# A change to a kernel

A Trainium2 kernel in Tile. Each change is traced through the code before it is run; then its result is given, and at the end why.

## The inputs

The reference program's inputs, by name, type and shape:

~~~text
x: float32 [8, 100, 512]
ctx_1024: float32 [8, 722, 512]
L0_attn_Wi: float32 [512, 512]
L0_attn_bi: float32 [512]
L0_attn_Wg: float32 [512, 512]
L0_attn_bg: float32 [512]
L0_attn_Wo: float32 [512, 512]
L0_attn_bo: float32 [512]
L0_xattn_gamma_media: float32 [512]
L0_xattn_beta_media: float32 [512]
L0_xattn_gamma_lat: float32 [512]
L0_xattn_beta_lat: float32 [512]
L0_xattn_Wq: float32 [512, 1024]
L0_xattn_bq: float32 [1024]
L0_xattn_Wkv: float32 [512, 2048]
L0_xattn_bkv: float32 [2048]
L0_xattn_Wo: float32 [1024, 512]
L0_xattn_bo: float32 [512]
L0_ffn_Wr: float32 [512, 8]
L0_ffn_br: float32 [8]
L0_ffn_W1: float32 [8, 512, 2048]
L0_ffn_W2: float32 [8, 2048, 512]
~~~

## The kernel

This version passes the check below. Parts that the changes do not touch are left out, as marked.

~~~python
from contextlib import ExitStack, nullcontext
import concourse.bass as bass
import concourse.tile as tile
from concourse import mybir
from concourse.masks import make_identity
from concourse._compat import with_exitstack
F32 = mybir.dt.float32
FR = mybir.dt.float32r
F16 = mybir.dt.float16
I32 = mybir.dt.int32
U32 = mybir.dt.uint32
AF = mybir.ActivationFunctionType
# ... lines 13 to 16 left out
P = 128
B, TQ, D = 8, 100, 512
NT = B * TQ
KD = D // P
M = 722
S = M + TQ
# ... lines 23 to 25 left out
NE, FF = 8, 2048
EPS = 1e-5
# ... lines 28 to 30 left out
HALF = 384, 416
NTT = 7
GROUPS = (0, (128, 128)), (256, (128, 128)), (512, (128, 128, 32))
MANUAL = {mybir.EngineType.PE, mybir.EngineType.DVE, mybir.EngineType.Activation}
class Rows:
    def __init__(me, kern, u, j):
        me.kern, me.nc = kern, kern.nc
        me.u, me.j, me.n = u, j, GROUPS[u % 3][1][j]
        me.c = slice(j * P, j * P + me.n)
    def products(me):
# ... lines 41 to 53 left out
        me.s = sp.rearrange("p a c -> p (a c)")[:, :S]
        me.a = me.kern.ap.tile([P, 950], F32, tag="a", name=f"a{u}_{j}")
# ... lines 56 to 62 left out
        me.s = me.a[:, :S]
    def max(me):
        n = me.n
        me.mx = me.kern.small.tile([P, 1], F32, tag="mx", name="mx")[:n]
        me.sm = me.kern.small.tile([P, 1], F32, tag="sm", name="sm")[:n]
        me.nc.vector.tensor_reduce(me.mx, me.s[:n], AX.X, ALU.max)
        me.nc.vector.tensor_scalar(me.mx, me.mx, -SCALE, None, ALU.mult)
    def exp(me):
        me.nc.scalar.activation(me.a[:me.n, :S], me.s[:me.n], AF.Exp, bias=me.mx, scale=SCALE, accum_out=me.sm)
# ... lines 72 to 76 left out
    def turn(me):
        n = me.n
        me.t = {}
        for k0, k1 in ((0, 4), (4, 7)) if n == P else ((0, 7),):
            t = me.kern.tr(f"at{me.u}_{me.j}_{k0}")
            if n < P:
                t = t.rearrange("p k n -> p (k n)")[:, :NKT * n].rearrange("p (k n) -> p k n", n=n)
            for k in range(k0, k1):
                me.nc.tensor.transpose(t[:, k - k0, :n], me.a[:n, k * P:(k + 1) * P], me.kern.ident[:n, :n])
            me.t[k0] = t[:, :k1 - k0, :n]
    def high(me, k0, k1):
        me.nc.scalar.copy(me.at[0][:, k0:k1, me.c], me.t[k0])
    def low(me, k0, k1):
        me.nc.vector.tensor_tensor(me.at[1][:, k0:k1, me.c], me.t[k0], me.at[0][:, k0:k1, me.c].bitcast(F32), ALU.subtract)
# ... lines 91 to 96 stand in the diff
        nc = tc.nc
        self.const = ctx.enter_context(tc.tile_pool(name="const", bufs=1))
        self.dram = ctx.enter_context(tc.tile_pool(name="scratch", bufs=1, space=DRAM))
        self.ps = ctx.enter_context(tc.tile_pool(name="ps", bufs=2, space=PSUM))
        self.small = ctx.enter_context(tc.tile_pool(name="small", bufs=4))
        self.ident = self.const.tile([P, P], F32, name="ident")
        make_identity(nc, self.ident)
        self.nw = 0
        self.mhalf = self.const.tile([P, 8], F32, name="mhalf")
        nc.gpsimd.memset(self.mhalf, -0.5)
    def pools(self, st):
        return lambda n, bufs, side="left": st.enter_context(
            self.tc.tile_pool(name=n, bufs=bufs, side=side, reuse_waits="tile"))
    def big(self, name):
        return self.ps.tile([P, 2, 512], F32, tag="big", name=name)
    def acc(self, name):
        return self.ps.tile([P, 512], F32, tag="acc", name=name)
    def tr(self, name):
        return self.ps.tile([P, 4, P], F32, tag="tr", name=name)
    def split(self, hi, lo, src):
        self.nc.scalar.copy(hi, src)
        self.nc.vector.tensor_tensor(lo, src, hi.bitcast(F32), ALU.subtract)
    def mm3(self, out, pairs, late=False):
# ... lines 120 to 126 stand in the diff
            self.nc.tensor.matmul(out, a, b, start=(q == 0), stop=(q == 3 * n - 1))
    def rows_bcast(self, pool, src, n, parts, name):
        t = pool.tile([parts, n], F32, name=name)
        self.nc.sync.dma_start(t, src.rearrange("(o n) -> o n", o=1).to_broadcast([parts, n]))
        return t
    def rstd(self, out, var, n, parts):
        self.nc.vector.tensor_scalar(out, var, EPS, None, ALU.add)
        self.nc.gpsimd.tensor_tensor(out, out, self.mhalf[:parts, :n], ALU.pow)
    def stats(self, mv, src, parts):
# ... lines 136 to 163 stand in the diff
        return raw
    def weight_pair(self, splits, i, name):
        return [splits[i % len(splits)].tile([P, 4, 512], FR, tag=t, name=f"{name}_{t[1:]}") for t in ("whi", "wlo")]
    def phase_ab(self, cst):
        nc, tc, io = self.nc, self.tc, self.io
        self.x1d = self.dram.tile([B, TQ, D], F32, name="x1d")
        self.lnd = self.dram.tile([2, B, TQ, D], F32, name="lnd")
        self.lntd = self.dram.tile([2, B, P, KD, TQ], F32, name="lntd")
        self.qpd = [self.dram.tile([P, KD, 4, ROWS], F32, name=f"qpd{i}") for i in range(2)]
        with ExitStack() as st:
            pool = self.pools(st)
            one, t2, wp = pool("ab1", 1), pool("abt", 3), pool("abw", 3)
            a2s, ast = st.enter_context(ExitStack()), st.enter_context(ExitStack())
            a2 = self.pools(a2s)("a2", 2, "right")
            wa = self.pools(ast)("wa", 1, "right")
            def col(src, n, name):
# ... lines 180 to 222 stand in the diff
            gl = self.rows_bcast(one, io["gl"], D, TQ, "gl")
# ... lines 224 to 295 stand in the diff
                        pt = [self.acc(f"qp{hp}{dt}{hf}{j}") for j in range(2)]
                    else:
                        pt = self.big(f"qp{hp}{dt}{hf}")
                        pt = [pt[:, j, :] for j in range(2)]
                    stg = sp.tile([P, 4, 2, TQ], F32, tag="s", name=f"stg{hp}{dt}{hf}")
                    for j in range(2):
                        h = (2 * hp + j) % 4
                        self.mm3(pt[j][:, :400], [((w[0][:, h, d], w[1][:, h, d]), (q[0][:, j, c], q[1][:, j, c]))])
                    for j in range(2):
# ... lines 305 to 339 stand in the diff
            q_heads(0, 1)
# ... lines 341 to 346 stand in the diff
            self.prep(0, 1)
            q_keys(2, 0)
            self.prep(0, 2)
            q_keys(3, 0)
            self.prep(0, 3)
            q_heads(2, 1)
            self.prep(0, 4)
            q_heads(3, 1)
            self.prep(0, 5)
            raw = one.tile([P, KD, NT], F32, tag="T1", name="qraw0")
            self.load_queries(0, raw)
            self.load_queries(1)
            q_keys(1, 1)
            self.split_queries(0, one.tile([P, KD, NT], FR, tag="T0", name="q_0"), raw)
            self.first_rows = [Rows(self, 0, j) for j in range(2)]
            for r in self.first_rows:
                r.products()
# ... lines 364 to 366 left out
            q_keys(2, 1)
            q_keys(3, 1)
    def media(self, cst):
# ... lines 370 to 372 left out
        self.gm = self.rows_bcast(gb, self.io["gm"], D, P, "gm")
        self.bm = self.rows_bcast(gb, self.io["bm"], D, P, "bm")
        self.raws, self.xts, self.qs, self.qraws = {}, {}, {}, {}
    def load_rows(self, b):
        for kt in range(6):
            n = min(P, M - kt * P)
            self.raws[b, kt] = self.rawp.tile([P, D], F32, tag="raw", name=f"raw{b}_{kt}")
            self.nc.sync.dma_start(self.raws[b, kt][:n], self.io["ctx"][b, kt * P:kt * P + n, :])
    def load_latents(self, b):
        self.xts[b] = [(self.xtb if b % 2 else self.xta).tile([P, KD, S], FR, tag=f"xt{i}", name=f"xt{i}_{b}") for i in range(2)]
        for i in range(2):
            self.nc.sync.dma_start(self.xts[b][i][:, :, M:].bitcast(F32), self.lntd[i, b])
    def load(self, b):
        self.load_latents(b)
        self.load_rows(b)
    def load_queries(self, u, raw=None):
        r0, rows = GROUPS[u % 3]
        n = sum(rows)
        if raw is None:
            raw = self.qraws[u] = (self.qrp if u % 2 else self.qp).tile([P, KD, 288], F32, tag="qraw", bufs=1, name=f"qraw{u}")
        self.nc.sync.dma_start(raw[:, :, :n], self.qpd[u // 12][:, :, u // 3 % 4, r0:r0 + n])
    def split_queries(self, u, t, raw):
        n = sum(GROUPS[u % 3][1])
        self.nc.scalar.copy(t[:, :, :n], raw[:, :, :n])
        self.nc.vector.tensor_tensor(t[:, :, 320:576], raw[:, :, :256], t[:, :, :256].bitcast(F32), ALU.subtract)
# ... lines 398 to 414 stand in the diff
        with ExitStack() as st:
            pool = self.pools(st)
            self.xtb, self.qp, two, xnp, otp, one = pool("cxtb", 1), pool("cq", 2), pool("c2", 2), pool("cxn", 9), pool("cot", 2), pool("c1", 1)
            self.init_slots(one)
            raws, xts, xns = self.raws, self.xts, {}
            def keys(b, kt):
                if kt == 6:
                    n = S - 6 * P
                    t = xnp.tile([P, D], FR, tag="x6", bufs=2, name=f"x6_{b}")
                    nc.gpsimd.memset(t[32:64].bitcast(F32), 0.0)
                    for i in range(2):
                        nc.sync.dma_start(t[64 * i:64 * i + n].bitcast(F32), self.lnd[i, b, 6 * P - M:])
                    xns[b, kt] = t
                    return
                t = [xnp.tile([P, D], FR, tag=f"xn{i}", name=f"xn{i}_{b}_{kt}") for i in range(2)]
                xns[b, kt] = t
                n = min(P, M - kt * P)
                nc.scalar.copy(t[0][:n], raws[b, kt][:n])
                if kt == 5:
                    for i in range(2):
                        nc.sync.dma_start(t[i][n:].bitcast(F32), self.lnd[i, b, :P - n])
            def keys_low(b, kt):
                if kt < 6:
                    n = min(P, M - kt * P)
# ... lines 439 to 444 left out
            class Values:
                def __init__(me, u, at):
                    me.u, me.at, me.b, me.n = u, at, u // 3, sum(GROUPS[u % 3][1])
                    me.ot = otp.tile([P, KD, 288], F32, tag="ot", name=f"ot{u}")
                    me.o = {}
                def products(me, dt):
                    at, n = me.at, me.n
                    d = slice(dt * P, (dt + 1) * P)
                    o = me.o[dt] = self.acc(f"o{me.u}_{dt}")[:, :n]
                    for kt in range(6):
                        x = xns[me.b, kt]
                        nc.tensor.matmul(o, x[1][:, d], at[0][:, kt, :n], start=(kt == 0), stop=False)
                        nc.tensor.matmul(o, x[0][:, d], at[1][:, kt, :n], start=False, stop=False)
                        nc.tensor.matmul(o, x[0][:, d], at[0][:, kt, :n], start=False, stop=False)
                    x = xns[me.b, 6]
                    nc.tensor.matmul(o, x[:118, d], at[0][:118, 6, :n], start=False, stop=False)
                    nc.tensor.matmul(o, x[:54, d], at[1][:54, 6, :n], start=False, stop=True)
                def copy(me, dt):
                    (nc.scalar.copy if dt % 2 else nc.vector.tensor_copy)(me.ot[:, dt, :me.n], me.o[dt])
                    if dt == KD - 1 and me.u < 3 * B - 1:
                        me.store()
                def store(me):
                    r0, t0 = GROUPS[me.u % 3][0], me.b * TQ
                    cut = min(max(HALF[0] - t0, 0), TQ)
                    for half, a, z in ((0, 0, cut), (1, cut, TQ)):
# ... lines 470 to 478 left out
                        for h0, h1, q0, q1 in runs:
# ... lines 480 to 483 left out
                            else:
                                o = h0 * TQ - r0
                                src = me.ot[:, :, o:o + (h1 - h0) * TQ].rearrange("p k (h q) -> p k h q", q=TQ)
                                for k in range(KD):
                                    nc.sync.dma_start(dst[:, k], src[:, k, :, q0:q1])
            class Norms:
                def __init__(me, u):
                    b = u // 3 + 1
                    me.tiles = [(raws[b, kt], min(P, M - kt * P)) for kt in range(u % 3 * 2, u % 3 * 2 + 2)] if b < B else []
                def stats(me):
                    if not me.tiles:
                        return
                    me.mv = self.small.tile([P, 2, 2], F32, tag="mv2", name="mv2")
                    me.r = self.small.tile([P, 2], F32, tag="r2", name="r2")
                    st = self.small.tile([P, 2, 6], F32, tag="st2", name="st2")
                    n = min(n for x, n in me.tiles)
                    for i, (x, n) in enumerate(me.tiles):
                        nc.vector.bn_stats(st[:n, i, :], x[:n])
                    for i, (x, n) in enumerate(me.tiles):
                        nc.vector.bn_aggr(me.mv[:n, i, :], st[:n, i, :])
                    if n == P:
                        self.rstd(me.r, me.mv[:, :, 1], 2, P)
                    else:
                        for i, (x, n) in enumerate(me.tiles):
                            self.rstd(me.r[:n, i:i + 1], me.mv[:n, i, 1:2], 1, n)
                def center(me):
                    for i, (x, n) in enumerate(me.tiles):
                        nc.vector.scalar_tensor_tensor(x[:n], x[:n], me.mv[:n, i, 0:1], self.gm[:n], ALU.subtract, ALU.mult)
                def scale(me):
                    for i, (x, n) in enumerate(me.tiles):
                        nc.vector.scalar_tensor_tensor(x[:n], x[:n], me.r[:n, i:i + 1], self.bm[:n], ALU.mult, ALU.add)
# ... lines 515 to 521 stand in the diff
                    self.load_latents(b + 1)
                if (u + 1) % 3 == 0 and b + 2 < B:
                    self.load_rows(b + 2)
                self.fill_slots(u - 3)
                if u == 15:
                    self.load_consts()
                at = [two.tile([P, NKT, 288], FR, tag=f"at{i}", name=f"at{i}_{u}") for i in range(2)]
                r = [Rows(self, u, j) for j in range(len(GROUPS[u % 3][1]))] if u else self.first_rows
                for i in r:
                    i.at = at
                kts = ((0, 1, 2), (3, 4, 5, 6), ())[u % 3]
                if not u:
                    queries(1)
                    r[0].turn()
                    r[0].put(0, 4)
                    r[0].put(4, 7)
# ... lines 538 to 544 left out
                if u > 1:
                    norm.scale()
                    norm = Norms(u + 1)
# ... lines 548 to 588 left out
                if u == 1:
                    norm.scale()
                    norm = Norms(2)
# ... lines 592 to 625 left out
            norm = Norms(0)
# ... lines 627 to 629 left out
            with tc.manual_schedule(engines=MANUAL):
                for u in range(3 * B):
                    at, norm = unit(u, v, norm)
# ... lines 633 to 637 left out
    def load_consts(self):
        nc, io, c = self.nc, self.io, self.const
# ... lines 640 to 644 left out
    def init_slots(self, one):
        nc = self.nc
        W, NO = D + 4, 6
# ... lines 648 to 659 left out
    def phase_de(self):
        nc, tc, io = self.nc, self.tc, self.io
        NO, W = 6, D + 4
# ... lines 663 to 674 left out
            xs = one.tile([P, NTT, W], F32, name="xs")
            slot = one.tile([P, NTT], U32, name="slot")
# ... lines 677 to 682 left out
    def dense(self, wp, xs, slot, eo, nov, more):
        nc, tc, io = self.nc, self.tc, self.io
        W, NO, V = D + 4, 6, nc.vector
# ... lines 686 to 689 left out
            def load(i):
                half, h = i // H, i % H
                n = HALF[half]
                raws[half, h] = []
                for j in range(2):
                    t = orp.tile([P, 2, HALF[1]], F32, tag="oraw", name=f"oraw{half}{h}{j}")[:, :, :n]
                    self.before = nc.sync.dma_start(t, self.otd[half][:, 2 * j:2 * j + 2, h, :]).ins
                    raws[half, h].append(t)
            def weight(i, src, name):
                raw = wp[0][i % 2].tile([P, 4, 512], F32, tag="wraw", name=name + "_raw")
                nc.sync.dma_start(raw, src)
                hi = wp[1][i].tile([P, 4, 512], FR, tag="whi", name=name + "_hi")
# ... lines 702 to 788 left out
                mv = small.tile([P, 2], F32, tag="mv", name="mv")[:n]
# ... lines 790 to 792 left out
            def turn(t):
                n = rows(t)
                ps = self.tr(f"xr{t}")
                for k in range(KD):
                    nc.tensor.transpose(ps[:, k, :n], xs[:n, t, k * P:(k + 1) * P], self.ident[:n, :n])
                xrT[t] = two.tile([P, KD, P], F32, tag="xrT", bufs=1, name=f"xrT{t}")
                nc.scalar.copy(xrT[t][:, :, :n], ps[:, :, :n])
# ... lines 800 to 1019 left out
    def experts(self, wp, xs, slot, eo, nov):
        nc, tc, io = self.nc, self.tc, self.io
        W = D + 4
        with ExitStack() as st:
            pool = self.pools(st)
            two, three = pool("x2", 2), pool("x3", 3)
            raws, expert_of = {}, {}
            sp = [mybir.EngineType.SP]
            def load(j, end):
                for n in range(self.nw, min(j + 8, end)):
                    i, c = n // 8, n % 8
                    if i >= NE and i not in expert_of:
                        expert_of[i] = nc.values_load(eo[0:1, i - NE:i - NE + 1], engines=sp, min_val=0, max_val=NE - 1)
                    w = io["W1" if c < 4 else "W2"]
                    w = w[i] if i < NE else w[bass.ds(expert_of[i], 1)].rearrange("o d f -> (o d) f")
                    w = w[:, c * 512:(c + 1) * 512] if c < 4 else w[(c - 4) * 512:(c - 3) * 512, :]
                    raws[n] = self.weight_raw(wp[0], n, w.rearrange("(k p) f -> p k f", p=P), f"w{n}")
                    self.nw = n + 1
            splits = dict(enumerate(self.first[1]))
            def split(j, end):
                for n in range(self.ns, min(j + 1, end)):
                    load(n, end)
                    hi, lo = splits[n] = self.weight_pair(wp[1], n, f"w{n}")
                    raw = raws.pop(n)
                    self.split(hi, lo, raw)
                    self.ns = n + 1
            rows = {}
            over = two.tile([P, 6], U32, tag="over", bufs=1, name="over")
            def fetch(i):
                x = rows[i] = two.tile([P, W], F32, tag="xb", bufs=4, name=f"xb{i}")
                if i < NE:
                    nc.sync.dma_start(x, self.xsd[i * P:(i + 1) * P, :])
                else:
                    nc.gpsimd.indirect_dma_start(
                        out=x, out_offset=None, in_=self.xsd[:, :], in_offset=bass.IndirectOffsetOnAxis(ap=over[:, i - NE:i - NE + 1], axis=0),
                        bounds_check=(NE + 1 + NTT) * P - 1, oob_is_err=False)
            def normal(i):
                x, y = rows[i], self.bn.tile([P, D], F32, tag="bn", name=f"bn{i}")
                nc.scalar.activation(y, x[:, :D], AF.Identity, bias=x[:, D + 2:D + 3], scale=x[:, D + 3:])
# ... lines 1059 to 1071 stand in the diff
                    if c == 1:
                        finish()
                    if c == 2 and i == 0:
                        fetch(0)
                        fetch(1)
                    if c > 1 and 2 * i + c - 2 < NTT:
                        scatter_over(2 * i + c - 2)
                    if c == 0 and i == NE - 3:
# ... lines 1080 to 1083 left out
                    a = self.big(f"h{i}_{c}")[:, 0, :]
                    self.mm3(a, [((xT[0][:, k, :], xT[1][:, k, :]), (w[0][:, k, :], w[1][:, k, :])) for k in range(KD)], i == c == 0)
                    hs[c] = three.tile([P, 512], F32, tag="h", name=f"h{i}_{c}")
                    nc.scalar.activation(hs[c], a, AF.Gelu)
                    if c:
                        turn(c - 1)
                y = self.acc(f"y{i}")
                for c in range(4):
                    if c == (0 if i else 2) and nxt is not None:
                        xn = normal(nxt)
                    split(8 * i + c + 6, end)
# ... lines 1095 to 1101 left out
                    for k in range(4):
                        ah, al, bh, bl = hT[c][0][:, k, :], hT[c][1][:, k, :], w[0][:, k, :], w[1][:, k, :]
# ... lines 1104 to 1124 left out
            st = self.first[0]
            with tc.manual_schedule(engines=MANUAL | {mybir.EngineType.SP, mybir.EngineType.Pool}):
                for i in range(NE + 2):
                    st = block(i, st, i + 1 if i < NE + 1 else None, NE + 1)
# ... lines 1129 to 1143 left out
def kernel(**inputs):
# ... lines 1145 to 1163 left out
    arrays, io = {}, {}
    for name, v in host.items():
        v = np.ascontiguousarray(v)
        arrays["in_" + name] = v
        io[name] = nc.dram_tensor("in_" + name, v.shape, mybir.dt.from_np(v.dtype), kind="ExternalInput").ap()
    io["out"] = nc.dram_tensor("out", (NT, D), F32, kind="ExternalOutput").ap()
# ... lines 1170 to 1173 left out
~~~

## The check

Each version is built for the chip and then run in the instruction-level simulator with its race detector on. The run must end, and the outputs must be finite and agree with the reference within bounds. A version can fail by a data race, a semaphore race, a deadlock, NaN or inf, wrong values, a read of memory that it has not written, or a refusal by the build. The simulator fills memory that was never written with NaN and refuses most reads of bytes that still belong to an earlier tile. Tile gives a tile its slot at its first write; tiles of one tag take their slots in the order in which the code first writes them, while other ready work may be reordered; a deadlock over slots is found when the kernel is built. The race detector takes semaphore waits and drains, with what follows from them, as order. Queue order serves between TensorE's matmuls and transposes, except in the row-tile case below; on another engine it does not order a compute instruction's write after an earlier compute instruction's read, whatever the distance. It also counts as data races, when nothing orders them, two engines on one PSUM bank and 32-partition quadrant, reads included; two matmuls from different row tiles of one tiling mode into one bank and quadrant; and two Pool instructions in which different Q7 cores both read or both write the same 16 partitions, the cores being counted from each operand's start partition. A wait on an engine's compute instruction covers its earlier compute instructions. Most reads of SBUF or PSUM bytes last written under another tensor's name are refused, padding included.

## Change 1, to the kernel above

~~~diff
--- before.py
+++ after.py
@@ -91,6 +91,44 @@
     def put(me, k0, k1):
         me.high(k0, k1)
         me.low(k0, k1)
+class Norm:
+    def __init__(me, kern, x, n, twice=False):
+        me.kern, me.nc, me.x, me.n, me.twice = kern, kern.nc, x, n, twice
+    def stats(me):
+        me.st = me.kern.small.tile([P, 6], F32, tag="st", name="st")[:me.n]
+        me.nc.vector.bn_stats(me.st, me.x)
+    def rstd(me):
+        me.mv = me.kern.small.tile([P, 2], F32, tag="mv", name="mv")[:me.n]
+        me.r = me.kern.small.tile([P, 1], F32, tag="r", name="r")[:me.n]
+        me.nc.vector.bn_aggr(me.mv, me.st)
+        if me.twice:
+            me.nc.vector.tensor_scalar(me.r, me.mv[:, 1:2], 1.0 + EPS, EPS * EPS, ALU.mult, ALU.add)
+        else:
+            me.nc.vector.tensor_scalar(me.r, me.mv[:, 1:2], EPS, None, ALU.add)
+        me.nc.gpsimd.tensor_tensor(me.r, me.r, me.kern.mhalf[:me.n, :1], ALU.pow)
+    def plain(me):
+        me.nc.vector.tensor_scalar(me.x, me.x, me.mv[:, 0:1], me.r, ALU.subtract, ALU.mult)
+    def center(me, out, g):
+        me.out = out
+        me.nc.vector.scalar_tensor_tensor(out, me.x, me.mv[:, 0:1], g, ALU.subtract, ALU.mult)
+    def scale(me, b):
+        me.nc.vector.scalar_tensor_tensor(me.out, me.out, me.r, b, ALU.mult, ALU.add)
+class Turn:
+    def __init__(me, kern, hi, lo, src, parts, name):
+        me.kern, me.hi, me.lo, me.src, me.n, me.name = kern, hi, lo, src, parts, name
+    def turn(me):
+        t = me.kern.tr(me.name)
+        for k in range(KD):
+            me.kern.nc.tensor.transpose(t[:, k, :me.n], me.src[:, k * P:(k + 1) * P], me.kern.ident[:me.n, :me.n])
+        me.t = t[:, :, :me.n]
+    def high(me):
+        me.kern.nc.scalar.copy(me.hi, me.t)
+    def low(me):
+        me.kern.nc.vector.tensor_tensor(me.lo, me.t, me.hi.bitcast(F32), ALU.subtract)
+    def put(me):
+        me.turn()
+        me.high()
+        me.low()
 class Kern:
     def __init__(self, ctx, tc, io):
         self.tc, self.nc, self.io = tc, tc.nc, io
@@ -120,7 +158,7 @@
         n = len(pairs)
         todo = [(i, j) for i in range(n) for j in (0, 1, 2)]
         if late:
-            todo.sort(key=lambda p: p[1] == 0)
+            todo.sort(key=lambda p: -p[1])
         for q, (i, j) in enumerate(todo):
             (ah, al), (bh, bl) = pairs[i]
             a, b = ((al, bh), (ah, bl), (ah, bh))[j]
@@ -136,28 +174,6 @@
         st = self.small.tile([P, 6], F32, tag="st", name="st")
         self.nc.vector.bn_stats(st[:parts], src)
         self.nc.vector.bn_aggr(mv, st[:parts])
-    def norm(self, out, src, parts, act=False):
-        mv = self.small.tile([P, 2], F32, tag="mv", name="mv")[:parts]
-        r = self.small.tile([P, 1], F32, tag="r", name="r")[:parts]
-        self.stats(mv, src, parts)
-        self.rstd(r, mv[:, 1:2], 1, parts)
-        if act:
-            self.nc.vector.scalar_tensor_tensor(mv[:, 0:1], mv[:, 0:1], -1.0, r, ALU.mult, ALU.mult)
-            self.nc.scalar.activation(out, src, AF.Identity, bias=mv[:, 0:1], scale=r)
-        else:
-            self.nc.vector.tensor_scalar(out, src, mv[:, 0:1], r, ALU.subtract, ALU.mult)
-    def norm_affine(self, out, src, g, b, parts):
-        mv = self.small.tile([P, 2], F32, tag="mv", name="mv")[:parts]
-        r = self.small.tile([P, 1], F32, tag="r", name="r")[:parts]
-        self.stats(mv, src, parts)
-        self.rstd(r, mv[:, 1:2], 1, parts)
-        self.nc.vector.scalar_tensor_tensor(out, src, mv[:, 0:1], g, ALU.subtract, ALU.mult)
-        self.nc.vector.scalar_tensor_tensor(out, out, r, b, ALU.mult, ALU.add)
-    def transpose_split(self, hi, lo, src, parts, name):
-        t = self.tr(name)
-        for k in range(KD):
-            self.nc.tensor.transpose(t[:, k, :parts], src[:, k * P:(k + 1) * P], self.ident[:parts, :parts])
-        self.split(hi, lo, t[:, :, :parts])
     def weight_raw(self, raws, i, src, name):
         raw = raws[i % len(raws)].tile([P, 4, 512], F32, tag="wraw", name=name + "_raw")
         self.nc.sync.dma_start(raw, src)
@@ -180,43 +196,47 @@
                 t = one.tile([P, n], F32, name=name)
                 nc.scalar.dma_start(t, src.rearrange("(t p) -> p t", p=P), allow_slow_non_contiguous=True)
                 return t
+            class Weight:
+                def __init__(me, hi, lo, parts, name):
+                    me.hi, me.lo, me.raw = hi, lo, []
+                    for i, src in enumerate(parts):
+                        me.raw.append(wp.tile([P] + list(src.shape[1:]), F32, tag="wraw", name=f"{name}_raw{i}"))
+                        nc.sync.dma_start(me.raw[i], src)
+                def high(me, i):
+                    nc.scalar.copy(me.hi[i], me.raw[i])
+                def low(me, i, eng=nc.vector):
+                    eng.tensor_tensor(me.lo[i], me.raw[i], me.hi[i].bitcast(F32), ALU.subtract)
             def piece(w, et, name):
-                raw = wp.tile([P, KD, 256], F32, tag="wraw", name=name + "_raw")
-                nc.sync.dma_start(raw, io[w][:, et * 256:(et + 1) * 256].rearrange("(k p) e -> p k e", p=P))
                 t = [wa.tile([P, KD, 256], FR, name=f"{name}_{i}") for i in range(2)]
-                nc.scalar.copy(t[0], raw)
-                (nc.gpsimd if name == "wg0" else nc.vector).tensor_tensor(t[1], raw, t[0].bitcast(F32), ALU.subtract)
-                return t
+                return Weight([t[0]], [t[1]], [io[w][:, et * 256:(et + 1) * 256].rearrange("(k p) e -> p k e", p=P)], name)
             def weight(src, name):
                 hi = wp.tile([P, 4, 512], FR, tag="whi", name=name + "_hi")
                 lo = wp.tile([P, 4, 512], FR, tag="wlo", name=name + "_lo")
+                k = [slice(0, 2), slice(2, 4)]
+                w = Weight([hi[:, i, :] for i in k], [lo[:, i, :] for i in k], [src[:, i, :] for i in k], name)
+                w.all = hi, lo
+                return w
+            def split(w):
                 for i in range(2):
-                    raw = wp.tile([P, 2, 512], F32, tag="wraw", name=f"{name}_raw{i}")
-                    k = slice(2 * i, 2 * i + 2)
-                    nc.sync.dma_start(raw, src[:, k, :])
-                    self.split(hi[:, k, :], lo[:, k, :], raw)
-                return hi, lo
+                    w.high(i)
+                    w.low(i)
             xnT = [one.tile([P, KD, NT], FR, tag=f"T{i}", name=f"xnT{i}") for i in range(2)]
             def load_x(p):
-                x = a2.tile([TQ, 2, D], F32, tag="x", name=f"x{p}")
+                x = a2.tile([TQ, 2, D], F32, tag="x", bufs=3, name=f"x{p}")
                 nc.sync.dma_start(x, io["x"][2 * p:2 * p + 2].rearrange("b t d -> t b d"))
                 return x
-            def norm_x(p, x):
-                for j in range(2):
-                    b = 2 * p + j
-                    xn = a2.tile([TQ, D], F32, tag="xn", name=f"xn{b}")
-                    self.norm(xn, x[:, j, :], TQ, act=p > 1)
-                    c = slice(b * TQ, (b + 1) * TQ)
-                    self.transpose_split(xnT[0][:, :, c], xnT[1][:, :, c], xn, TQ, f"xnp{b}")
             xs = [load_x(0), load_x(1)]
             bg, bi = col(io["bg"], 4, "bg"), col(io["bi"], 4, "bi")
-            norm_x(0, xs[0])
-            wg = [piece("WgT", 0, "wg0")]
-            wi = [piece("WiT", 0, "wi0")]
-            norm_x(1, xs[1])
-            wg.append(piece("WgT", 1, "wg1"))
-            wi.append(piece("WiT", 1, "wi1"))
-            xs = [load_x(2), load_x(3)]
+            wg, wi = [], []
+            for et in range(2):
+                wg.append(piece("WgT", et, f"wg{et}"))
+                wi.append(piece("WiT", et, f"wi{et}"))
+            xs += [load_x(2), load_x(3)]
+            ins = [Norm(self, xs[b // 2][:, b % 2, :], TQ) for b in range(B)]
+            turns = []
+            for b in range(B):
+                c = slice(b * TQ, (b + 1) * TQ)
+                turns.append(Turn(self, xnT[0][:, :, c], xnT[1][:, :, c], ins[b].x, TQ, f"xnp{b}"))
             wo = weight(io["WoT"].rearrange("(k p) e -> p k e", p=P), "wo")
             bq = col(io["bq"], H, "bq")
             bo = self.rows_bcast(one, io["bo"], D, TQ, "bo")
@@ -224,72 +244,97 @@
             bl = self.rows_bcast(one, io["bl"], D, TQ, "bl")
             box = self.rows_bcast(one, io["box"], D, TQ, "box")
             hT = [[t2.tile([P, 2, NT], FR, tag=f"h{i}", name=f"hT{i}_{p}") for i in range(2)] for p in range(2)]
-            def gates(hf, et):
-                c = slice(hf * 400, hf * 400 + 400)
-                e = slice(et % 2 * P, (et % 2 + 1) * P)
-                pt = self.big(f"ug{hf}{et}")
-                for i, w in ((1, wg[et // 2]), (0, wi[et // 2])):
-                    self.mm3(pt[:, i, :400], [((w[0][:, k, e], w[1][:, k, e]), (xnT[0][:, k, c], xnT[1][:, k, c])) for k in range(KD)])
-                g = a2.tile([P, 2, 400], F32, tag="g", name=f"g{hf}{et}")
-                g, u = g[:, 0, :], g[:, 1, :]
-                nc.scalar.activation(g, pt[:, 1, :400], AF.Sigmoid, bias=bg[:, et:et + 1])
-                nc.vector.tensor_scalar(u, g, -1.0, 1.0, ALU.mult, ALU.add)
-                nc.vector.scalar_tensor_tensor(u, pt[:, 0, :400], bi[:, et:et + 1], u, ALU.add, ALU.mult)
-                nc.vector.memset(g.rearrange("p (b t) -> p b t", t=TQ)[:, :, 0:1], 0.0)
-                h = a2.tile([P, 400], F32, tag="h", name=f"h{hf}{et}")
-                nc.vector.tensor_tensor_scan(h, g, u, 0.0, ALU.mult, ALU.add)
-                t = hT[et // 2]
-                self.split(t[0][:, et % 2, c], t[1][:, et % 2, c], h)
+            class Gate:
+                def __init__(me, hf, et):
+                    me.hf, me.et, me.c = hf, et, slice(hf * 400, hf * 400 + 400)
+                def products(me):
+                    e, et = slice(me.et % 2 * P, (me.et % 2 + 1) * P), me.et
+                    me.pt = self.big(f"ug{me.hf}{et}")
+                    for i, w in ((1, wg[et // 2]), (0, wi[et // 2])):
+                        self.mm3(me.pt[:, i, :400], [((w.hi[0][:, k, e], w.lo[0][:, k, e]), (xnT[0][:, k, me.c], xnT[1][:, k, me.c])) for k in range(KD)], late=True)
+                def scan(me):
+                    pt, et = me.pt, me.et
+                    g = a2.tile([P, 2, 400], F32, tag="g", name=f"g{me.hf}{et}")
+                    g, u = g[:, 0, :], g[:, 1, :]
+                    nc.scalar.activation(g, pt[:, 1, :400], AF.Sigmoid, bias=bg[:, et:et + 1])
+                    nc.vector.tensor_scalar(u, g, -1.0, 1.0, ALU.mult, ALU.add)
+                    nc.vector.scalar_tensor_tensor(u, pt[:, 0, :400], bi[:, et:et + 1], u, ALU.add, ALU.mult)
+                    nc.vector.memset(g.rearrange("p (b t) -> p b t", t=TQ)[:, :, 0:1], 0.0)
+                    me.h = a2.tile([P, 400], F32, tag="h", name=f"h{me.hf}{et}")
+                    nc.vector.tensor_tensor_scan(me.h, g, u, 0.0, ALU.mult, ALU.add)
+                def split(me):
+                    t = hT[me.et // 2]
+                    self.split(t[0][:, me.et % 2, me.c], t[1][:, me.et % 2, me.c], me.h)
+            class Latents:
+                def __init__(me, b):
+                    me.b, me.c = b, slice(b * TQ, (b + 1) * TQ)
+                def load(me):
+                    me.x = a2.tile([TQ, D], F32, tag="xr", name=f"xr{me.b}")
+                    nc.sync.dma_start(me.x, io["x"][me.b])
+                    nc.gpsimd.tensor_tensor(me.x, me.x, bo, ALU.add)
+                def products(me):
+                    c, w = me.c, wo.all
+                    me.load()
+                    me.o = self.acc(f"o{me.b}")
+                    self.mm3(me.o[:TQ], [((hT[k // 2][0][:, k % 2, c], hT[k // 2][1][:, k % 2, c]), (w[0][:, k, :], w[1][:, k, :])) for k in range(KD)])
+                def norm(me):
+                    b = me.b
+                    nc.vector.tensor_tensor(me.x, me.x, me.o[:TQ], ALU.add)
+                    n = Norm(self, me.x, TQ, twice=True)
+                    n.stats()
+                    n.rstd()
+                    me.y = a2.tile([TQ, D], F32, tag="y", name=f"lat{b}")
+                    n.center(me.y, gl)
+                    n.scale(bl)
+                    z = a2.tile([TQ, D], F32, tag="z", bufs=1, name=f"x1_{b}")
+                    nc.gpsimd.tensor_tensor(z, me.x, box, ALU.add)
+                    nc.sync.dma_start(self.x1d[b], z)
+                def turn(me):
+                    if not lnT:
+                        lnT.extend(one.tile([P, KD, NT], FR, tag=f"T{i}", name=f"lnT{i}") for i in range(2))
+                    me.t = Turn(self, lnT[0][:, :, me.c], lnT[1][:, :, me.c], me.y, TQ, f"lnp{me.b}")
+                    me.t.put()
+                def rows(me):
+                    b = me.b
+                    t = [a2.tile([TQ, D], FR, tag=f"ln{i}", bufs=1, name=f"ln{i}_{b}") for i in range(2)]
+                    nc.scalar.copy(t[0], me.y)
+                    nc.gpsimd.tensor_tensor(t[1], me.y, t[0].bitcast(F32), ALU.subtract)
+                    for i in range(2):
+                        nc.sync.dma_start(self.lnd[i, b], t[i].bitcast(F32))
+                        nc.sync.dma_start(self.lntd[i, b], lnT[i][:, :, me.c].bitcast(F32))
+            hT = [[t2.tile([P, 2, NT], FR, tag=f"h{i}", name=f"hT{i}_{p}") for i in range(2)] for p in range(2)]
             lnT = []
-            def latents(b):
-                if not lnT:
-                    lnT.extend(one.tile([P, KD, NT], FR, tag=f"T{i}", name=f"lnT{i}") for i in range(2))
-                c = slice(b * TQ, (b + 1) * TQ)
-                x = a2.tile([TQ, D], F32, tag="xr", name=f"xr{b}")
-                nc.sync.dma_start(x, io["x"][b])
-                nc.gpsimd.tensor_tensor(x, x, bo, ALU.add)
-                o = self.acc(f"o{b}")
-                self.mm3(o[:TQ], [((hT[k // 2][0][:, k % 2, c], hT[k // 2][1][:, k % 2, c]), (wo[0][:, k, :], wo[1][:, k, :])) for k in range(KD)])
-                nc.vector.tensor_tensor(x, x, o[:TQ], ALU.add)
-                z = a2.tile([TQ, D], F32, tag="z", bufs=1, name=f"x1_{b}")
-                nc.gpsimd.tensor_tensor(z, x, box, ALU.add)
-                nc.sync.dma_start(self.x1d[b], z)
-                y = a2.tile([TQ, D], F32, tag="y", name=f"lat{b}")
-                self.norm(y, x, TQ, act=True)
-                self.norm_affine(y, y, gl, bl, TQ)
-                return y
-            def latents2(b, y):
-                c = slice(b * TQ, (b + 1) * TQ)
-                self.transpose_split(lnT[0][:, :, c], lnT[1][:, :, c], y, TQ, f"lnp{b}")
-                t0 = a2.tile([TQ, D], FR, tag="ln0", bufs=1, name=f"ln0_{b}")
-                t1 = a2.tile([TQ, D], FR, tag="ln1", bufs=1, name=f"ln1_{b}")
-                nc.scalar.copy(t0, y)
-                nc.gpsimd.tensor_tensor(t1, y, t0.bitcast(F32), ALU.subtract)
-                for i, t in ((0, t0), (1, t1)):
-                    nc.sync.dma_start(self.lnd[i, b], t.bitcast(F32))
-                    nc.sync.dma_start(self.lntd[i, b], lnT[i][:, :, c].bitcast(F32))
             wqk = {}
             qTs = {}
             def qk_weights(hh):
                 cw = slice(hh * 512, hh * 512 + 512)
                 wqk[hh] = (weight(io["Wq"][:, cw].rearrange("(k p) e -> p k e", p=P), f"wq{hh}"),
                            weight(io["WkT"][cw, :].rearrange("(h p) d -> p h d", p=P), f"wk{hh}"))
+            class Heads:
+                def __init__(me, hp, hf):
+                    me.hp, me.c = hp, slice(hf * 400, hf * 400 + 400)
+                    me.name = f"q{hp}_{hf}"
+                def products(me):
+                    hp, c, w = me.hp, me.c, wqk[me.hp // 2][0].all
+                    if hp not in qTs or c.start == 0:
+                        qTs[hp] = [t2.tile([P, 2, NT], FR, tag=f"h{i}", name=f"qT{i}_{hp}") for i in range(2)]
+                    me.pt = self.big(me.name)
+                    for j in range(2):
+                        e = slice((2 * hp + j) % 4 * P, ((2 * hp + j) % 4 + 1) * P)
+                        self.mm3(me.pt[:, j, :400], [((w[0][:, k, e], w[1][:, k, e]), (lnT[0][:, k, c], lnT[1][:, k, c])) for k in range(KD)])
+                def split(me):
+                    q = qTs[me.hp]
+                    for j in range(2):
+                        h = 2 * me.hp + j
+                        nc.scalar.activation(q[0][:, j, me.c], me.pt[:, j, :400], AF.Identity, bias=bq[:, h:h + 1])
+                        nc.vector.scalar_tensor_tensor(q[1][:, j, me.c], me.pt[:, j, :400], bq[:, h:h + 1], q[0][:, j, me.c].bitcast(F32), ALU.add, ALU.subtract)
             def q_heads(hp, hf):
-                if hf == 0:
-                    qTs[hp] = [t2.tile([P, 2, NT], FR, tag=f"h{i}", name=f"qT{i}_{hp}") for i in range(2)]
+                q = Heads(hp, hf)
+                q.products()
+                q.split()
+            def q_keys(hp, hf, between=()):
                 c = slice(hf * 400, hf * 400 + 400)
-                w = wqk[hp // 2][0]
-                pt = self.big(f"q{hp}_{hf}")
-                for j in range(2):
-                    e = slice((2 * hp + j) % 4 * P, ((2 * hp + j) % 4 + 1) * P)
-                    self.mm3(pt[:, j, :400], [((w[0][:, k, e], w[1][:, k, e]), (lnT[0][:, k, c], lnT[1][:, k, c])) for k in range(KD)])
-                for j in range(2):
-                    h = 2 * hp + j
-                    nc.scalar.activation(qTs[hp][0][:, j, c], pt[:, j, :400], AF.Identity, bias=bq[:, h:h + 1])
-                    nc.vector.scalar_tensor_tensor(qTs[hp][1][:, j, c], pt[:, j, :400], bq[:, h:h + 1], qTs[hp][0][:, j, c].bitcast(F32), ALU.add, ALU.subtract)
-            def q_keys(hp, hf):
-                c = slice(hf * 400, hf * 400 + 400)
-                w, q = wqk[hp // 2][1], qTs[hp]
+                w, q = wqk[hp // 2][1].all, qTs[hp]
                 for dt in range(KD):
                     d = slice(dt * P, (dt + 1) * P)
                     if dt % 2:
@@ -305,35 +350,117 @@
                         eng = nc.scalar.copy if j else nc.vector.tensor_copy
                         eng(stg[:, :, j, :], pt[j][:, :400].rearrange("p (b q) -> p b q", q=TQ))
                     nc.sync.dma_start(self.qpd[hf][:, dt, :, hp * 200:(hp + 1) * 200], stg.rearrange("p b j q -> p b (j q)"))
-            gates(0, 0)
-            gates(0, 1)
-            norm_x(2, xs[0])
-            gates(0, 2)
-            norm_x(3, xs[1])
-            gates(0, 3)
-            ys = {}
-            for b in range(4):
-                gates(1, b)
-                if b > 1:
-                    latents2(b - 2, ys[b - 2])
-                ys[b] = latents(b)
+                    for f in between[dt:dt + 1]:
+                        f()
+            G = {(hf, et): Gate(hf, et) for hf in range(2) for et in range(4)}
+            L = [Latents(b) for b in range(B)]
+            with tc.manual_schedule(engines=MANUAL):
+                for b in (0, 2):
+                    for i in (b, b + 1):
+                        ins[i].stats()
+                    for i in (b, b + 1):
+                        ins[i].rstd()
+                wg[0].high(0)
+                wg[0].low(0, nc.gpsimd)
+                for b in range(4):
+                    ins[b].plain()
+                    turns[b].turn()
+                    turns[b].high()
+                for b in range(4):
+                    turns[b].low()
+                wi[0].high(0)
+                wi[0].low(0)
+                G[0, 0].products()
+                wg[1].high(0)
+                wg[1].low(0)
+                for b in (4, 5):
+                    ins[b].stats()
+                for b in (4, 5):
+                    ins[b].rstd()
+                wi[1].high(0)
+                wi[1].low(0, nc.gpsimd)
+                G[0, 0].scan()
+                G[0, 1].products()
+                for b in (4, 5):
+                    ins[b].plain()
+                G[0, 0].split()
+                for b in (6, 7):
+                    ins[b].stats()
+                for b in (6, 7):
+                    ins[b].rstd()
+                for b in (4, 5):
+                    turns[b].put()
+                G[0, 1].scan()
+                G[0, 2].products()
+                for b in (6, 7):
+                    ins[b].plain()
+                G[0, 1].split()
+                for b in (6, 7):
+                    turns[b].put()
+                G[0, 2].scan()
+                G[0, 3].products()
+                G[0, 2].split()
+                for i in range(2):
+                    wo.high(i)
+                    wo.low(i, nc.gpsimd)
+                G[1, 0].products()
+                G[0, 3].scan()
+                G[0, 3].split()
+                L[0].products()
+                G[1, 0].scan()
+                G[1, 0].split()
+                G[1, 1].products()
+                L[0].norm()
+                L[1].products()
+                G[1, 1].scan()
+                G[1, 1].split()
+                G[1, 2].products()
+                L[1].norm()
+                G[1, 3].products()
+                G[1, 2].scan()
+                G[1, 2].split()
+                L[0].turn()
+                L[0].rows()
+                L[2].products()
+                G[1, 3].scan()
+                L[1].turn()
+                L[1].rows()
+                G[1, 3].split()
+                L[3].products()
+                L[2].norm()
+                L[4].products()
+                L[3].norm()
+                L[2].turn()
+                L[2].rows()
+                L[3].turn()
+                L[3].rows()
             ast.close()
             sp = pool("stg", 4)
             qk_weights(0)
-            ys[4] = latents(4)
-            latents2(2, ys[2])
-            ys[5] = latents(5)
-            latents2(3, ys[3])
-            q_heads(0, 0)
-            ys[6] = latents(6)
-            latents2(4, ys[4])
-            ys[7] = latents(7)
-            q_heads(1, 0)
-            latents2(5, ys[5])
-            q_keys(0, 0)
-            latents2(6, ys[6])
-            q_keys(1, 0)
-            latents2(7, ys[7])
+            Q = {hp: Heads(hp, 0) for hp in range(2)}
+            with tc.manual_schedule(engines=MANUAL):
+                for w in wqk[0]:
+                    for i in range(2):
+                        w.high(i)
+                        w.low(i, nc.gpsimd)
+                Q[0].products()
+                L[4].norm()
+                Q[0].split()
+                Q[1].products()
+                L[5].products()
+                Q[1].split()
+                L[4].turn()
+                L[4].rows()
+                L[6].products()
+                L[5].norm()
+                L[7].products()
+                L[6].norm()
+                L[5].turn()
+                L[5].rows()
+                q_keys(0, 0, [L[7].norm, L[6].turn, L[6].rows])
+                L[7].turn()
+                L[7].rows()
+                q_keys(1, 0)
             a2s.close()
             self.media(cst)
             self.load(0)
@@ -341,6 +468,8 @@
             q_heads(1, 1)
             q_keys(0, 1)
             qk_weights(1)
+            for w in wqk[1]:
+                split(w)
             q_heads(2, 0)
             self.prep(0, 0)
             q_heads(3, 0)
@@ -398,17 +527,18 @@
         if n > 256:
             self.nc.vector.tensor_tensor(t[:, :, 288:320], raw[:, :, 256:288], t[:, :, 256:288].bitcast(F32), ALU.subtract)
         self.qs[u] = t
-    def media_norm(self, b, kt):
-        n = min(P, M - kt * P)
-        x = self.raws[b, kt][:n]
-        self.norm_affine(x, x, self.gm[:n], self.bm[:n], n)
     def media_turn(self, b, kt):
         n = min(P, M - kt * P)
         c = slice(kt * P, kt * P + n)
-        self.transpose_split(self.xts[b][0][:, :, c], self.xts[b][1][:, :, c], self.raws[b, kt][:n], n, f"xp{b}_{kt}")
+        return Turn(self, self.xts[b][0][:, :, c], self.xts[b][1][:, :, c], self.raws[b, kt][:n], n, f"xp{b}_{kt}")
     def prep(self, b, kt):
-        self.media_norm(b, kt)
-        self.media_turn(b, kt)
+        n = min(P, M - kt * P)
+        x = Norm(self, self.raws[b, kt][:n], n)
+        x.stats()
+        x.rstd()
+        x.center(x.x, self.gm[:n])
+        x.scale(self.bm[:n])
+        self.media_turn(b, kt).put()
     def phase_c(self, cst):
         nc, tc, io = self.nc, self.tc, self.io
         self.otd = [self.dram.tile([P, KD, H, n], F32, name=f"otd{i}") for i, n in enumerate(HALF)]
@@ -515,7 +645,7 @@
             def turn_media(u, i):
                 b = u // 3 + 1
                 if b < B:
-                    self.media_turn(b, u % 3 * 2 + i)
+                    self.media_turn(b, u % 3 * 2 + i).put()
             def unit(u, v, norm):
                 b = u // 3
                 if u % 3 == 0 and b + 1 < B:
@@ -1059,13 +1189,13 @@
                 return y
             def begin(i, y):
                 xT = [two.tile([P, KD, P], FR, tag=f"bT{j}", name=f"bT{j}_{i}") for j in range(2)]
-                self.transpose_split(xT[0], xT[1], y, P, f"bx{i}")
+                Turn(self, xT[0], xT[1], y, P, f"bx{i}").put()
                 return xT
             def block(i, xT, nxt, last):
                 hT, hs, out, end = {}, {}, None, 8 * (last + 1)
                 def turn(c):
                     t = [two.tile([P, 4, P], FR, tag=f"hT{c}{j}", bufs=1, name=f"hT{j}_{i}_{c}") for j in range(2)]
-                    self.transpose_split(t[0], t[1], hs[c], P, f"hx{i}_{c}")
+                    Turn(self, t[0], t[1], hs[c], P, f"hx{i}_{c}").put()
                     hT[c] = t
                 for c in range(4):
                     split(8 * i + c + 2, end)
~~~

### Trace

1. The diff, hunk by hunk.
- `Norm` and `Turn` classes replace `norm`, `norm_affine` and `transpose_split`: small tags `st`, `mv`, `r` (4 buffers) and PSUM tag `tr` (2).
- `mm3` late order: sort key is now `-p[1]`.
- `Weight`, `piece`, `weight`: loads at construction into `wraw` (3), the splits later. `x` gets 3 buffers and `xn` disappears.
- `Gate`, `Latents`, `Heads`: split stages over `big` (2), `acc` (2), `xr`, `y`, `g`, `h`, and `t2` tags `h0`/`h1`. `hT` is assigned twice.
- The driver becomes two `manual_schedule(engines=MANUAL)` blocks, with `q_keys` taking `between` callbacks.
- `prep`, `media_turn`, `turn_media`, `begin`, `turn` become calls on the new classes.

2. Arithmetic of `twice=True`. The old code normalised x twice: the first scale is 1/sqrt(v+e), and the variance after it is v/(v+e). The combined scale is 1/sqrt(v + e(v+e)) = 1/sqrt(v(1+e)+e²). The new line computes `mv[:, 1:2], 1.0 + EPS, EPS * EPS, ALU.mult, ALU.add` and then the power -0.5. The values agree.

3. `mm3` with late: j=2 for all pairs, then j=1, then j=0. `start=(q == 0)` and `stop=(q == 3 * n - 1)` use the sorted position, so one start and one stop remain. Only the order of the sum changes.

4. Can the first norms stall on `tr`? PE order is turns 0, 1, 2, 3, and `tr` has 2 slots, so turn 2 waits for `turns[0].low()`. DVE order is plain 0..3, then low 0..3. The plains need only Pool's power results. low 0 needs turn 0 and high 0, and ACT has high 0 ahead of high 2. So low 0 runs, turn 2 runs, and no cycle forms.

5. `wraw`: wg0, wi0, wg1 fill three slots; wi1 waits for `wg[0].low(0, nc.gpsimd)`, which needs only wg0's load and its ACT copy. wo_raw0 waits for wi0's low and wo_raw1 for wg1's. x3 waits for x0, released by turns 0 and 1. None of these waits on something behind itself.

6. `big` through the gates: G02 needs G00's scan; on DVE that scan stands before G01's. G12 needs G10's scan, G13 needs G11's, and each stands earlier in the code. PE order puts `G[1, 3].products()` before `L[0].turn()`, so xnT's last read precedes the first write of lnT in T0/T1 (one buffer). L0..L3 read columns 0 to 399, whose four splits end with `G[0, 3].split()` before `L[0].products()`. L4 reads columns from 400, after `G[1, 3].split()`.

7. Double assignment of `hT`. The first four tiles are never written, so they take no slot. `Gate.split` and `Latents.products` look up `hT` when called and see the second set. Two written tiles per tag h0/h1 remain: hT_0 and hT_1. This is harmless.

8. `xr`, `y`, `acc` in block one. L2's xr needs L0.norm, L3's needs L1.norm, and L4's needs L2.norm, each earlier. y of L2 needs L0.rows, earlier. acc for L4 needs L2.norm, earlier; `L[3].norm()` follows `L[4].products()` and its acc is the other slot. At the end of the block acc holds only L4, not yet normed.

9. Block two: tags h0/h1 have how many slots? `one, t2, wp = pool("ab1", 1), pool("abt", 3), pool("abw", 3)` gives three. hT_0 and hT_1 hold two. `Q[0].split()` writes qT_0 into the third. `Q[1].split()` first writes qT_1, the fourth tile of the tag. It needs a slot that hT_0 or hT_1 gives up. qT_0 cannot go, since `q_keys(0, 0, ...)` reads it later.

10. When is an hT released? `L[b].products()` reads `hT[k // 2][...]` for k = 0..3, so both hT_0 and hT_1 are read by every L up to `L[7].products()`. In the code: `Q[1].products()`, `L[5].products()`, `Q[1].split()`, `L[4].turn()`, `L[4].rows()`, `L[6].products()`, `L[5].norm()`, `L[7].products()`. So the write in `Q[1].split()` waits for L7's matmuls, on another engine. That alone is not a cycle: PE could still run ahead.

11. Can PE reach L7's matmuls while ACT and DVE stand at `Q[1].split()`? L5 takes the second acc slot beside L4, and L4's slot is free once `L[4].norm()` (before Q[0].split) has run. L4's transposes need a `tr` slot; earlier turns L2, L3 are finished on ACT and DVE, so one is free. `L[6].products()` takes L4's old acc slot. acc now holds L5 and L6. `L[7].products()` needs L5's slot, released by `nc.vector.tensor_tensor(me.x, me.x, me.o[:TQ], ALU.add)` in `L[5].norm()`.

12. That DVE instruction stands after `Q[1].split()`, whose DVE part is `nc.vector.scalar_tensor_tensor(q[1][:, j, me.c], ..., q[0]...)`. It writes qT1_1 (tag h1, also full) and reads qT0_1, which ACT cannot write yet. `MANUAL` holds PE, DVE and Activation, so DVE may not take L5.norm ahead of it. Cycle: Q1.split waits for the hT release; that release waits for L7's matmuls; L7's matmuls wait for L5's acc; L5.norm waits behind Q1.split on DVE.

13. Could a looser reading break the cycle? The acc tag has `bufs=2` from pool `ps`, and no other buffer count is given in `acc`. The old driver called `latents(7)` before `q_heads(1, 0)`, so hT was free when qT_1 was first written; that order is lost here. The first, unwritten hT set cannot add any slots.

14. Remaining places: `q_keys(0, 0, [...])` calls L7.norm after dt 0 and before dt 1's two acc tiles, and L6.norm is already earlier, so that part would be sound. SBUF: `x` grows by 4 KiB and `xn` frees 4 KiB, so there is no net growth. `prep` and the experts' `begin` and `turn` only rename the same sequence. Pool operands of the new lows are SBUF tiles, with no PSUM.

15. Weighing: one fault was found and it does not depend on timing, since slot counts and fixed engine orders close it. It should appear as a slot deadlock when the kernel is built, ahead of any simulated value. The forecast is a deadlock around qT_1, hT, acc and L5.norm.

Verdict before the run: it deadlocks (chance of passing: 4 in 100).

### Result

The version deadlocked.

~~~text
DeadlockException: Deadlock detected!
Tile wq1_hi_1237 (needed by I-1249, InstTensorCopy from kernel.py::206) is waiting for a slot of tag 'whi' of pool 'abw' (bufs=3); all of that tag's slots are held by wk0_hi_762, wo_hi_123, wq0_hi_756.
Tile wk1_raw1_1247 (needed by I-1248, InstDMACopy from kernel.py::204) is waiting for a slot of tag 'wraw' of pool 'abw' (bufs=3); all of that tag's slots are held by wk1_raw0_1245, wq1_raw0_1239, wq1_raw1_1241.
Tile a1_1_1966 (needed by I-1967, InstMemset from kernel.py::56) is waiting for a slot of tag 'a' of pool 'ca' (bufs=3); all of that tag's slots are held by a0_0_1643, a0_1_1678, a1_0_1915.
Tile qT0_1_823 (needed by I-866, InstActivation from kernel.py::329) is waiting for a slot of tag 'h0' of pool 'abt' (bufs=3); all of that tag's slots are held by hT0_0_143, hT0_1_145, qT0_0_778.
Tile xr7_915 (needed by I-916, InstDMACopy from kernel.py::273) is waiting for a slot of tag 'xr' of pool 'a2' (bufs=2); all of that tag's slots are held by xr5_850, xr6_885.
Tile o7_918 (needed by I-919, InstMatmult from kernel.py::165) is waiting for a slot of tag 'acc' of pool 'ps' (bufs=2); all of that tag's slots are held by o5_853, o6_888.
If the tiles on a line above must be live at the same time, raise bufs= for their tag or give some of them another tag.
  line 1300, in kernel: with tile.TileContext(nc) as tc:
~~~

## Trying a fix

Steps 9 to 12 found this fault. The message shows `qT0_1` refused a slot of `h0` (bufs=3) held by `hT0_0`, `hT0_1`, `qT0_0`, while `o7` lacks an `acc` slot, held by `o5`, `o6`. `Q[1].split()` must follow `L[7].products()` in the code.

~~~diff
--- before.py
+++ after.py
@@ -449,5 +449,4 @@
                 Q[1].products()
                 L[5].products()
-                Q[1].split()
                 L[4].turn()
                 L[4].rows()
@@ -455,4 +454,5 @@
                 L[5].norm()
                 L[7].products()
+                Q[1].split()
                 L[6].norm()
                 L[5].turn()
~~~

`L[5].norm()` now frees `o5` and `xr5` before any engine reaches `qT0_1`, so L7's matmuls finish and release both hT tiles and `wo_hi`. The Q1 `big` tile is held longer, but nothing asks for a third one before the split, and `q_keys(0, 0)` follows it. No buffer count changes. The remaining risk is a fault elsewhere in the large diff, such as a race that the build failure hid. Chance of passing: 86 in 100.

The patched version passed the check.

The run confirms that moving `Q[1].split()` is enough for the check; the patched version was not run on a chip. This cures the fault and gives up the split's early place beside L4, L5 and L6. The forecast's "before any engine reaches `qT0_1`" is false: `L[5].norm()` has no ACT instruction, so ACT may arrive first and wait. What counts is that DVE does `L[5].norm()` first. For the same reason "`Q[1].split()` must follow `L[7].products()` in the code" is too strict. The cycle of step 12 is open once the split stands behind `L[5].norm()`, since PE can then run L7's matmuls while the split waits. A place between the two calls was not run.

## Why change 1 failed

The rule is that a tile takes its slot at its first write, and a full tag gives one back only after the last use of a tile in it. The first half is in the check's text; the message shows the full tag with its holders, and the patched version's pass agrees with the second half; `MANUAL` in the code names the engines held in order. Before the change `latents(7)`, the last reader of hT, stood ahead of `q_heads(1, 0)`, which did products and split together.

On a chip. The build stops while the instructions are being ordered, so no program exists and nothing reaches a chip.

The trace in hindsight. The forecast was right. Step 9 decided it by counting three slots against a fourth tile; steps 10 to 12 closed the cycle, and the patched version's pass bears them out. Step 12 relied on `MANUAL` fixing the DVE order, which no printed line defines; the deadlock and the repair support it. Step 7's reading of the doubled `hT` as harmless is borne out too, since the patched version keeps it. The trace did not list the `xr` wait, a second wait on `L[5].norm()`, though it does not hold back L7's matmuls. The runs showed no second fault.

To carry over. When a change fixes engine order by hand, take each tile that needs a recycled slot, find the uses of the tile it replaces, and check that neither they nor anything they wait for stands behind the new tile's first write on a fixed-order engine.
